# A change to a kernel

A Trainium2 kernel in raw Bass. Each change is traced through the code before it is run; then its result is given, and at the end why.

## The inputs

From the reference program:

~~~python
kernel_name = 'mk_decoder_preln_d1_seqx_r8_9f3df1'
~~~

The reference program's inputs, by name, type and shape:

~~~text
x: float32 [16, 64, 512]
ctx_4096: float32 [16, 64, 512]
L0_attn_Wq: float32 [4096, 512]
L0_attn_bq: float32 [4096]
L0_attn_Wk: float32 [1024, 512]
L0_attn_bk: float32 [1024]
L0_attn_Wv: float32 [1024, 512]
L0_attn_bv: float32 [1024]
L0_attn_Wo: float32 [512, 4096]
L0_attn_M: float32 [8, 128, 128]
L0_attn_z: float32 [8, 128]
L0_xattn_Wq: float32 [512, 4096]
L0_xattn_Wk: float32 [512, 512]
L0_xattn_Wv: float32 [512, 512]
L0_xattn_Wo: float32 [4096, 512]
L0_ffn_router_weight: float32 [64, 512]
L0_ffn_router_bias: float32 [64]
L0_ffn_expert_bias: float32 [64, 512]
~~~

## The kernel

This version passes the check below. Parts that the changes do not touch are left out, as marked.

~~~python
import concourse.bass as bass
from concourse import mybir
from contextlib import ExitStack
def decoder_layer(
    nc: bass.Bass,
    x_in: bass.AP,
    ctx_in: bass.AP,
    attn_Wq: bass.AP,
    attn_bq: bass.AP,
    attn_Wo: bass.AP,
    attn_M: bass.AP,
    attn_z: bass.AP,
# ... lines 13 to 20 left out
):
    F = mybir.dt.float32
    R = mybir.dt.float32r
# ... lines 24 to 27 left out
    B, S, D = x_in.shape
    NT = B * S // P
    KC = D // P
    NTOK = B * S
    HALF = NTOK // 2
    H = attn_Wq.shape[0] // P
    MH = attn_M.shape[0]
    GREP = H // MH
    KV = x_Wk.shape[1] // P
    GH = H // KV
# ... lines 38 to 41 left out
    assert (NT, KC, H, MH, KV, GH, NE) == (8, 4, 32, 8, 4, 8, 64)
    x_tiles = x_in.rearrange("b s d -> (b s) d").rearrange("(t p) d -> p t d", p=P)
    ctx_tiles = ctx_in.rearrange("b s d -> (b s) d").rearrange("(t p) d -> p t d", p=P)
    out_tiles = out.rearrange("b s d -> (b s) d").rearrange("(t p) d -> p t d", p=P)
# ... lines 46 to 53 left out
    keys_dram = nc.dram_tensor("keys_dram", (KV, 2, P, NTOK), F, kind="Internal").ap()
    vals_dram = nc.dram_tensor("vals_dram", (2, NTOK, KV * P), F, kind="Internal").ap()
    q_dram = nc.dram_tensor("q_dram", (KV, NT, P, GH // 2, 2 * P), F, kind="Internal").ap()
    ctx = ExitStack()
    with ctx:
# ... lines 59 to 83 left out
        wofT = sb("wofT", [P, 2, D], R, first)
        memT = sb("memT", [P, 2, P], R, first)
        mem = sb("mem", [P, MH // 2, P], F, first)
        xn = sb("xn", [P, 2, D], F, first)
# ... lines 88 to 93 left out
        resid = sb("resid", [P, NT, D])
# ... lines 95 to 100 left out
        kvout = sb("kvout", [P, D], F, first)
        wofold = sb("wofold", [P, 2, KC, P], F, first)
        spare = sb("spare", [P, D], F, first)
        first.close()
        qbuf = sb("qbuf", [P, 4096])
        oT = sb("oT", [P, 2, GH, P], R)
# ... lines 107 to 111 left out
        wq_raw = sb("wq_raw", [P, KC, 2 * P])
        bank = [ctx.enter_context(nc.psum_tensor(f"bank{i}", [P, 512], F)) for i in range(8)]
        ctxT = regA[:, :, :].rearrange("p a (k n) -> p a k n", k=KC)
        sigT = regA[:, :, :].rearrange("p a (m n) -> p a m n", m=MH)
        memwo = regB[:, :, :].rearrange("p a (m n) -> p a m n", m=MH)
        wo = regA[:, :, :].rearrange("p a (h n) -> p a h n", h=GH)
        tblocks = regC[:, :, :].rearrange("p r (a c n) -> p r a c n", a=2, c=2)
        q_stage = qbuf[:, 0:2048].rearrange("p (f b h s) -> p f b h s", f=2, b=8, h=2)
        q_ring = qbuf[:, 2048:4096].rearrange("p (r j b h s) -> p r j b h s", r=2, j=GH // 2, b=2, h=2)
# ... lines 121 to 123 left out
        def wqaT(a, quad):
            return quarter(2 * a + quad).rearrange("p (m k n) -> p m k n", m=4, k=KC)
        def wkv2(a, w):
            return quarter(2 * w + a).rearrange("p (k n) -> p k n", k=KC)
        def wkv1(a, w):
            return regB[:, a, 2048 * w:2048 * (w + 1)].rearrange("p (k n) -> p k n", k=KC)
# ... lines 130 to 135 left out
        def x_block(kh, half, a):
            return xnT[:, a, kh, half, :, :]
# ... lines 138 to 144 left out
        woa_raw = raw16[:, :].rearrange("p (r o g n) -> p r o g n", r=2, o=KC, g=GREP)
# ... lines 146 to 148 left out
        wo_raw = raw16[:, :].rearrange("p (h n) -> p h n", h=GH)
        wkv_raw = rawk[:, :].rearrange("p (w k n) -> p w k n", w=2, k=KC)
# ... lines 151 to 154 left out
        e_xn = raw16[:, 0:2 * D].rearrange("p (r n) -> p r n", r=2)
        e_xnT = raw16[:, 2 * D:4 * D].rearrange("p (r k n) -> p r k n", r=2, k=KC)
        e_out = raw16[:, 4 * D:6 * D].rearrange("p (r n) -> p r n", r=2)
        def e_late(i):
            return qbuf[:, i * D:(i + 1) * D]
        def e_xn_of(e):
            return e_late(2 * (NT - 1 - e)) if e >= NT - 2 else e_xn[:, e % 2, :]
        def e_out_of(e):
            return e_late(2 * (NT - 1 - e) + 1) if e >= NT - 2 else e_out[:, e % 2, :]
        rout_rows = raw16[0:NE, 5 * D:6 * D]
        expert = raw16[:, 6 * D:7 * D]
        routT = raw16[:, 7 * D:7 * D + KC * NE].rearrange("p (k n) -> p k n", k=KC)
# ... lines 167 to 169 left out
        e_both = e_space[:, 0:2 * D].rearrange("p (a n) -> p a n", a=2)
        e_wT = e_space[:, 2 * D:2 * D + 2 * P].rearrange("p (r n) -> p r n", r=2)
        e_split = e_space[:, 2 * D + 2 * P:2 * D + 4 * P].rearrange("p (r n) -> p r n", r=2)
# ... lines 173 to 240 left out
        pv_done = sem("pv_done")
        oT_hi = sem("oT_hi")
        oT_lo = sem("oT_lo")
# ... lines 244 to 262 left out
        mix_done = sem("mix_done")
        e_weighted = sem("e_weighted")
        e_scaled = sem("e_scaled")
        e_out_ready = sem("e_out_ready")
        out_written = [sem("out_written0"), sem("out_written1")]
# ... lines 268 to 275 left out
        tr_order += [("latent", t) for t in range(NT)]
# ... lines 277 to 284 left out
        def tr(kind, i):
            return tr_order.index((kind, i))
# ... lines 287 to 292 left out
        def tr_bank(k):
# ... lines 294 to 296 left out
            if kind in ("ctx", "latent"):
# ... lines 298 to 304 left out
        def sig_bank(i):
            return bank[5 + i % 2]
        FOLD_BUFFER = (2, 0, 1, 2, 0, 1, 0, 1)
        def fold_raw(m):
            r = FOLD_BUFFER[m]
            return woa_third if r == 2 else woa_raw[:, r, :, :, :]
        def folded(m):
            return fold_raw(m)[:, :, 0, :] if m >= MH - 2 else wofold[:, m % 2, :, :]
        def fold_loads(m):
            return len([j for j in range(m + 1) if FOLD_BUFFER[j] == FOLD_BUFFER[m]])
        def output_in(i):
# ... lines 316 to 323 stand in the diff
            return bank[4] if t % 2 else bank[7]
        PAIRS = KV * GH // 2
        LEAD = 4
        def pair_of(g, t):
            return 4 * g + LEAD + (t + 1) // 2
        def has_pair(g, t):
            return not isinstance(g, int) or pair_of(g, t) < PAIRS
        def follows(p, n):
            return not isinstance(p, int) or p >= n
        def kv_count(slot, n):
            return 16 * len([j for j in range(n) if j % 3 == slot])
# ... lines 335 to 338 left out
        def _(sp):
# ... lines 340 to 360 left out
            for i in range(4):
                if i == 2:
                    load_fold(0)
                if i % 2 == 0:
                    sp.wait_ge(wkv_lo, 2 * i + KC)
                sp.dma_start(wqa_raw[:, 2 * i:2 * i + 2, :], wqa_heads[:, 2 * i:2 * i + 2, :])\
                  .then_inc(wqa_loaded[i], 16)
            for m in range(1, MH):
                if m < 3:
                    sp.wait_ge(tr_done, tr("ctx", 4 * m - 1) + 1)
# ... lines 371 to 373 left out
            sp.wait_ge(tr_done, tr("mem", EARLY - 1) + 1)
            sp.dma_start(mem[:, :, :], mem_heads[:, MH // 2:MH, :]).then_inc(mem_loaded, 16)
            sp.wait_ge(tr_done, tr("wo", MH - 1) + 1)
            load_wkv(0, 1)
            sp.dma_start(wo_raw, wo_rows[:, 0:GH, :]).then_inc(wo_loaded, 16)
# ... lines 379 to 401 left out
            def load_v(g, t):
                for s in range(2):
                    sp.dma_start(v_raw[s * S:(s + 1) * S, t % 2, :, :],
# ... lines 405 to 414 left out
            def step(g, t, last, first_step=False):
# ... lines 416 to 430 left out
                if t == 1 and not last:
                    sp.wait_ge(wo_lo, 8 * g + 8)
                    sp.dma_start(wo_raw, wo_rows[:, bass.ds(8 * g + 8, GH), :]).then_inc(wo_loaded, 16)
# ... lines 434 to 436 left out
                    p = pair_of(g, t)
                    if t % 2 == 0:
                        store_pair(g + (LEAD + t // 2) // 4, (t // 2) % 4, p)
                    elif has_pair(g, t + 4):
                        load_pair(p + 2)
            step(0, 0, False, True)
            with sp.Fori(0, 2) as g:
                for t in range(1, NT):
                    step(g, t, False)
                step(g + 1, 0, False)
# ... lines 447 to 452 stand in the diff
            for t in range(1, NT):
                step(KV - 1, t, True)
                if t >= 4:
                    store(t - 4)
                if t == 1:
                    sp.wait_ge(wo_lo, KV * GH)
                    sp.dma_start(rout_rows, router_w).then_inc(expert_loaded, 16)
                    sp.dma_start(rout_b, router_b.rearrange("(a n) -> a n", a=1).broadcast_to([P, NE]))\
# ... lines 461 to 470 stand in the diff
            nc.gpsimd.memset(ident[:, :], 0.0).then_inc(consts_set, 1)
            pool.wait_ge(consts_set, 2)
            nc.gpsimd.affine_select(out=ident[:, :], in_=ident[:, :], compare_op=ALU.not_equal, fill=1.0,
                                    base=0, pattern=[[-1, P]], channel_multiplier=1).then_inc(consts_set, 1)
            def root(k):
                pool.wait_ge(var_ready, k + 1)
                nc.gpsimd.tensor_tensor(rstd[:, :], vareps[:, :], neg_half[:, 0:1], ALU.pow)\
                    .then_inc(rstd_ready, 1)
            for r in range(2):
                pool.wait_ge(var_ready, r + 1)
                nc.gpsimd.tensor_tensor(x_rstd[:, 4 * r:4 * r + 4], x_vareps[:, 4 * r:4 * r + 4], neg_half[:, :],
                                        ALU.pow).then_inc(rstd_ready, 1)
            for m in range(MH):
                pool.wait_ge(woa_loaded[FOLD_BUFFER[m]], 16 * fold_loads(m))
                w = fold_raw(m)
                nc.gpsimd.tensor_tensor(w[:, :, 0:2, :], w[:, :, 0:2, :], w[:, :, 2:4, :], ALU.add)\
                    .then_inc(fold_half, 1)
                pool.wait_ge(fold_half, m + 1)
                if 2 <= m < MH - 2:
                    pool.wait_ge(tr_done, tr("wo", m - 2) + 1)
                nc.gpsimd.tensor_tensor(folded(m), w[:, :, 0, :], w[:, :, 1, :], ALU.add).then_inc(fold_done, 1)
# ... lines 492 to 495 left out
            def form_sums(p):
# ... lines 497 to 499 left out
                nc.gpsimd.tensor_tensor(raw_part(0, 1), raw_part(0, 1), raw_part(1, 1), ALU.add)\
# ... lines 501 to 513 left out
            def scale_expert(e):
                if e >= 2:
                    pool.wait_ge(out_written[e % 2], 16 * (e // 2))
                pool.wait_ge(e_sum_ready, e + 1)
                nc.gpsimd.tensor_tensor(e_out_of(e), e_xn_of(e), top[:, e % 2, 2, 2:3].broadcast_to([P, D]),
                                        ALU.mult).then_inc(e_weighted, 1)
                pool.wait_ge(e_weighted, e + 1)
                nc.gpsimd.tensor_tensor(e_out_of(e), e_out_of(e), resid[:, e, :], ALU.add).then_inc(e_scaled, 1)
            pool.wait_ge(form_lo, 4 * PAIRS)
            nc.gpsimd.memset(ones, 1.0).then_inc(ones_set, 1)
            for h in range(5, GH):
                pool.wait_ge(wo_hi, GH * (KV - 1) + h + 1)
                pool.wait_ge(wo_lo, GH * (KV - 1) + h)
                nc.gpsimd.tensor_tensor(wo[:, 1, h, :], wo_raw[:, h, :], wo[:, 0, h, :].bitcast(F), ALU.subtract)\
                    .then_inc(wo_lo, 1)
            for t in range(1, NT):
# ... lines 530 to 533 left out
                if t < NT - 1:
                    v_low(KV - 1, t + 1)
# ... lines 536 to 538 left out
        def _(pe):
# ... lines 540 to 550 left out
            def transpose_rows(k, rows):
                tr_free(k)
                for c in range(KC):
                    last = nc.tensor.transpose(tr_bank(k)[:, c * P:(c + 1) * P],
                                               rows[:, c * P:(c + 1) * P], ident[:, :])
                last.then_inc(tr_done, 1)
            def product(k, left, right):
                mm_free(k)
                terms = [(a, b, c) for c in range(KC) for a, b in PARTS]
# ... lines 560 to 563 left out
            def context_transposes(i, tiles=None):
                pe.wait_ge(ctx_loaded[i], 16)
                for t in tiles or (2 * i, 2 * i + 1):
                    transpose_rows(tr("ctx", t), ctx_raw[:, t, :])
            def keys(k, wkv, srcT, half, g):
                product(k,
                        lambda a, c: wkv(a, 1)[:, c, g * P:(g + 1) * P],
                        lambda b, c: srcT(b, c, half * HALF, HALF))
# ... lines 572 to 581 left out
            for t, c in ((0, 0), (0, 1), (1, 0), (1, 1), (0, 2), (1, 2), (0, 3), (1, 3)):
                if (t, c) == (0, 3):
                    context_transposes(1)
                pe.wait_ge(tr_used, tr("ctx", t) + 1)
                pe.wait_ge(wkv_lo, c + 1)
                for i, (a, b) in enumerate(PARTS):
                    last = nc.tensor.matmul(mm_bank(mm("vctx", t))[:, :], ctxT[:, a, c, t * P:(t + 1) * P],
                                            wkv1(b, 0)[:, c, :], start=c == 0 and i == 0,
                                            stop=c == KC - 1 and i == 2)
                if c == KC - 1:
                    last.then_inc(mm_done, 1)
            for t in range(2, NT):
                pe.wait_ge(tr_used, tr("ctx", t) + 1)
# ... lines 595 to 597 left out
            def memory_wq(m):
                if m % 2 == 0:
                    pe.wait_ge(wqa_loaded[m // 2], 16)
                transpose_rows(tr("wqa", m), wqa_raw[:, m, :])
            def x_transposes(t):
                pe.wait_ge(xn_ready, t + 1)
                transpose_rows(tr("x", t), xn[:, t % 2, :])
            def memory_transposes(m):
                k = tr("mem", m)
# ... lines 607 to 610 left out
            def wo_transposes(m):
                k = tr("wo", m)
                pe.wait_ge(fold_done, m + 1)
                tr_free(k)
                for c in range(KC):
# ... lines 616 to 618 left out
            def memory_weights(m):
                k = mm("memwo", m)
                mm_free(k)
                pe.wait_ge(tr_used, tr("wo", m) + 1)
# ... lines 623 to 627 left out
            pe.wait_ge(wkv_lo, 2 * KC)
            for i in range(NT):
# ... lines 630 to 640 left out
                keys(mm("kctx", i), wkv1, ctx_cols, i // KV, i % KV)
            def memory_query(i):
                tile, quad = divmod(i, 2)
                pe.wait_ge(tr_used, tr("wqa", MH - 1 if i else 3) + 1)
# ... lines 645 to 655 left out
            def memory_step(i):
                if i < 2 * NT - 1:
                    memory_query(i)
                if i == 2 * NT - 2:
                    memory_query(i + 1)
                if 1 <= i <= MH - EARLY:
                    memory_weights(i + EARLY - 1)
                if i < MH - EARLY:
                    memory_transposes(i + EARLY)
                if i >= 4:
                    memory_output(i - 4)
                if 2 <= i < 2 * NT + 2:
# ... lines 668 to 674 stand in the diff
            def memory_output(s):
                t, quad = divmod(s, 2)
                pe.wait_ge(sig_lo, s + 1)
                if s < 2:
                    pe.wait_ge(mm_dve, mm_dve_count(mm("memwo", (EARLY, MH)[s] - 1)))
                if quad == 0 and t >= 2:
                    pe.wait_ge(y_used, t - 1)
                for m in range(4 * quad, 4 * quad + 4):
                    for i, (a, b) in enumerate(PARTS):
                        last = nc.tensor.matmul(y_bank(t)[:, :],
                                                sigT[:, a, m, (t % 4) * P:(t % 4 + 1) * P],
                                                memwo[:, b, m, :], start=m == 0 and i == 0,
                                                stop=m == MH - 1 and i == 2)
                if quad:
                    last.then_inc(y_done, 1)
            def latent_transposes(t):
                pe.wait_ge(xn_ready, NT + t + 1)
                transpose_rows(tr("latent", t), xn[:, t % 2, :])
            for i in range(2 * NT + 4):
                memory_step(i)
# ... lines 695 to 702 stand in the diff
            pe.wait_ge(wkv_lo, 4 * KC)
            for i in range(NT):
                keys(mm("klat", i), wkv2, xn_cols, i // KV, i % KV)
            def pair_product(p, k_bank, i, right):
                for j, (c, (a, b)) in enumerate((c, ab) for c in range(2) for ab in PARTS):
                    last = nc.tensor.matmul(k_bank[:, :], forms[:, p[1], a, i, c, :], right(b)[:, c, :],
                                            start=j == 0, stop=j == 5)
                last.then_inc(q_done, 1)
            X, Y, Z = bank[2], bank[3], bank[6]
            def product_1(p):
# ... lines 713 to 756 left out
            def project(g, t, release, heads=range(GH)):
                n = 8 * g + t
                if heads[0] == 0:
                    pe.wait_ge(oT_lo, 2 * n + 2)
                    pe.wait_ge(proj_added, n + 1)
                for h in heads:
                    if t == 0:
                        pe.wait_ge(wo_lo, 8 * g + h + 1)
                    for i, (a, b) in enumerate(PARTS):
                        last = nc.tensor.matmul(bank[7][:, :], oT[:, a, h, :], wo[:, b, h, :],
                                                start=h == 0 and i == 0, stop=h == GH - 1 and i == 2)
                    if release and h < GH - 1:
                        last.then_inc(wo_used, 1)
                    if h == GH - 1:
                        last.then_inc(proj_done, 1)
            def router_transposes():
                pe.wait_ge(expert_loaded, 64)
                pe.wait_ge(q_summed, 7 * PAIRS)
                for c in range(KC):
# ... lines 776 to 778 left out
            def expert_transposes(e):
                if e >= NT - 2:
                    pe.wait_ge(proj_added, 8 * (KV - 1) + e + 2)
# ... lines 782 to 785 left out
                for c in range(KC):
# ... lines 787 to 789 left out
            def router_sums():
                pe.wait_ge(routT_ready, 1)
                pe.wait_ge(ones_set, 1)
                for c in range(KC):
                    nc.tensor.matmul(bank[3][:, NE:2 * NE], ones, routT[:, c, :], start=c == 0, stop=c == KC - 1)
            def expert_logits(e):
# ... lines 796 to 801 left out
                for c in range(KC):
                    last = nc.tensor.matmul(bank[3][:, 0:NE], e_xnT[:, e % 2, c, :], routT[:, c, :],
                                            start=c == 0, stop=c == KC - 1)
                last.then_inc(logits_done, 1)
            def expert_weights(e):
                pe.wait_ge(e_w_ready, e + 1)
                if e:
                    pe.wait_ge(e_wT_ready, e)
                nc.tensor.transpose(weights_bank(e)[:, 0:P], e_split[:, e % 2, :].bitcast(F), ident[:, :])\
                    .then_inc(e_wT_done, 1)
            def expert_mix(e):
                pe.wait_ge(e_wT_ready, e + 1)
                if e == 0:
# ... lines 815 to 822 stand in the diff
                n = 8 * g + t
                pair = (pair_of(g, t), (LEAD + (t + 1) // 2) % 2) if has_pair(g, t) else None
                if first_step:
                    pe.wait_ge(tr_used, tr("latent", NT - 1) + 1)
                    pe.wait_ge(q_kept, LEAD)
                else:
                    pe.wait_ge(q_loaded[t % 2], 16 * (4 * g + (t + 1) // 2))
                pe.wait_ge(k_loaded[t % 4], 16 * (2 * g + t // 4 + 1))
                for bb in range(2):
                    if not first_step:
                        pe.wait_ge(pT_lo, 2 * n - 1 + bb)
                    for p in range(4):
                        last = nc.tensor.matmul(bank[bb][:, p * P:(p + 1) * P],
                                                q_ring[:, t % 2, p, bb, :, :].rearrange("p h s -> p (h s)"),
                                                k_ring[:, t % 4, :, bb * S:(bb + 1) * S],
# ... lines 838 to 847 left out
                divided = not pair and not (last_group and t >= 2)
                front = range(GH - 2) if divided else range(GH)
                if last_group and t == 2:
# ... lines 851 to 856 left out
                if last_group and t >= 2:
                    expert_transposes(t - 2)
                if last_group and t >= 3:
# ... lines 860 to 866 left out
                if last_group and t >= 2:
                    expert_logits(t - 2)
                if last_group and t >= 3:
# ... lines 870 to 876 left out
                elif divided:
                    if t == 0:
                        project(g - 1, 7, True, range(GH - 2, GH))
                    else:
                        project(g, t - 1, False, range(GH - 2, GH))
                pe.wait_ge(v_lo, n + 1)
                for bb in range(2):
# ... lines 884 to 886 left out
                    else:
                        pe.wait_ge(oT_lo, 2 * n - 1 + bb)
# ... lines 889 to 891 left out
                    last.then_inc(pv_done, 1)
            step(0, 0, False, True)
            with pe.Fori(0, 2) as g:
                for t in range(1, NT):
                    step(g, t, False)
                step(g + 1, 0, False)
            for t in range(1, NT):
                step(2, t, False)
            step(3, 0, False)
            for t in range(1, NT):
                step(KV - 1, t, True)
            expert_transposes(NT - 2)
# ... lines 904 to 909 stand in the diff
            expert_weights(NT - 2)
            expert_transposes(NT - 1)
            expert_mix(NT - 2)
            expert_logits(NT - 1)
            expert_weights(NT - 1)
            expert_mix(NT - 1)
        @block.scalar
        def _(act):
            def high(dst, src):
                return nc.scalar.copy(dst, src)
# ... lines 920 to 923 left out
            def direct_high(p, slot):
# ... lines 925 to 927 left out
                high(form_dst(slot, 0, A11), raw_pair(0)).then_inc(form_hi, 1)
            def summed_high(p, slot):
                act.wait_ge(form_summed, 4 * p + 1)
                high(forms[:, slot, 0, S3, :, :], diff[:, :, :]).then_inc(form_hi, 1)
                act.wait_ge(form_summed, 4 * p + 2)
                high(form_dst(slot, 0, S1), raw_pair(1)).then_inc(form_hi, 1)
                act.wait_ge(form_summed, 4 * p + 4)
                high(form_dst(slot, 0, S2), raw_pair(0)).then_inc(form_hi, 1)
# ... lines 936 to 943 left out
            def v_high(g, t):
                act.wait_ge(v_loaded[t % 2], 32 * (4 * g + t // 2 + 1))
                high(v_ring[:, t % 2, :, 0, :], v_raw[:, t % 2, :, :]).then_inc(v_hi, 1)
            def wo_high(g, h):
                high(wo[:, 0, h, :], wo_raw[:, h, :]).then_inc(wo_hi, 1)
            def tr_high(k, dst, src=None):
                act.wait_ge(tr_done, k + 1)
                high(dst, tr_bank(k)[:, :] if src is None else src).then_inc(tr_hi, 1)
            def blocks(k):
                return tr_bank(k)[:, :].rearrange("p (c n) -> p c n", c=KC)
            def half_blocks(k):
                return tr_bank(k)[:, :].rearrange("p (a c n) -> p a c n", a=2, c=2)
            def wkv_high(w, wkv, loads, raw, chunks=range(KC)):
                for c in chunks:
                    if c % 2 == 0:
                        act.wait_ge(wkv_loaded[w][c // 2], 16 * loads)
                    high(wkv(0, w)[:, c, :], wkv_raw[:, raw, c, :]).then_inc(wkv_hi, 1)
            def ctx_high(t):
                tr_high(tr("ctx", t), ctxT[:, 0, :, t * P:(t + 1) * P], blocks(tr("ctx", t)))
# ... lines 963 to 972 left out
            def save_key(k, n, s, i):
                g, half = i % KV, i // KV
                save_kv(k, n, keys_dram[g, s, :, half * HALF:(half + 1) * HALF], True)
# ... lines 976 to 992 left out
            def memory_wq(m):
                tr_high(tr("wqa", m), wqaT(0, m // 4)[:, m % 4, :, :], blocks(tr("wqa", m)))
            def x_high(t):
                tr_high(tr("x", t), xn_tile(0, t), half_blocks(tr("x", t)))
            def memory_rows(m):
                tr_high(tr("mem", m), memT[:, 0, :], tr_bank(tr("mem", m))[:, 0:P])
                tr_high(tr("wo", m), wofT[:, 0, :], tr_bank(tr("wo", m))[:, :])
            def memory_weights(m):
                k = mm("memwo", m)
                act.wait_ge(mm_done, k + 1)
                high(memwo[:, 0, m, :], mm_bank(k)[:, :]).then_inc(mm_act, 1)
# ... lines 1004 to 1020 left out
            def latent_high(t):
                tr_high(tr("latent", t), xn_tile(0, t), half_blocks(tr("latent", t)))
            def memory_step(i):
# ... lines 1024 to 1036 left out
                if i >= 2:
# ... lines 1038 to 1041 left out
                    high(sigT[:, 0, 4 * quad:4 * quad + 4, (tile % 4) * P:(tile % 4 + 1) * P],
                         sig_bank(i - 2)[:, :].rearrange("p (m n) -> p m n", m=4)).then_inc(sig_hi, 1)
                if 1 <= i <= 2 * NT:
                    s = i - 1
                    act.wait_ge(rden_ready, s + 1)
                    for j in range(4):
                        last = nc.scalar.mul(sig[:, s % 3, j * P:(j + 1) * P], sig[:, s % 3, j * P:(j + 1) * P],
                                             rden[:, s % 2, j:j + 1])
                    last.then_inc(sig_scaled, 1)
            for i in range(2 * NT + 4):
                if i < 2 * NT + 2:
# ... lines 1053 to 1059 stand in the diff
            def save_latent_values(t):
                save_kv(mm("vlat", t), 16 + t, vals_dram[1, t * P:(t + 1) * P, :])
            def t_high(r):
                act.wait_ge(t_summed, (5, 7, 6, 8)[r])
# ... lines 1064 to 1072 stand in the diff
                    direct_high(0, 0)
                if t == 7:
                    summed_high(0, 0)
            for i in range(NT):
                save_key(mm("klat", i), 24 + i, 1, i)
                if i in (1, 2):
                    t_high(i - 1)
                if i == 4:
                    direct_high(1, 1)
            for r in (2, 3):
                t_high(r)
            for p in range(LEAD + 1):
# ... lines 1085 to 1090 left out
                for h in range(2 * p, min(2 * p + 2, GH)):
# ... lines 1092 to 1097 left out
            def save_expert_xn(e):
# ... lines 1099 to 1101 left out
                nc.scalar.copy(e_xnT[:, e % 2, :, :], bank[6][:, :].rearrange("p (k n) -> p k n", k=KC))\
                    .then_inc(e_xnT_ready, 1)
            def save_expert_weights(e):
                act.wait_ge(e_wT_done, e + 1)
                if e >= 2:
                    act.wait_ge(mix_done, e - 1)
                nc.scalar.copy(e_wT[:, e % 2, :], weights_bank(e)[:, 0:P]).then_inc(e_wT_ready, 1)
            def expert_high():
                act.wait_ge(expert_loaded, 64)
                act.wait_ge(q_done, 7 * PAIRS)
                high(e_both[:, 0, :], expert).then_inc(expert_hi, 1)
            def expert_exp(e):
                act.wait_ge(e_max_ready, e + 1)
                nc.scalar.activation(small[:, e % 2, 1, :], small[:, e % 2, 0, :], ACT.Exp,
                                     bias=top[:, e % 2, 1, 0:1], accum_out=top[:, e % 2, 2, 0:1])\
                    .then_inc(e_exp_done, 1)
            def step(g, t, last_group, first_step=False):
# ... lines 1119 to 1132 left out
                if not (last_group and t == 7):
                    if not first_step:
                        act.wait_ge(pv_done, 2 * n)
# ... lines 1136 to 1138 left out
                if t == 0 and not first_step:
                    act.wait_ge(wo_loaded, 16 * g + 16)
                    for h in range(4):
                        act.wait_ge(wo_used, (GH - 1) * (g - 1) + h + 1)
                        wo_high(g, h)
                if last_group and t == 2:
                    expert_high()
                if last_group and t >= 2:
                    save_expert_xn(t - 2)
                if last_group and t >= 3:
                    save_expert_weights(t - 3)
                for bb in range(2):
                    act.wait_ge(pT_done, 2 * n + bb + 1)
                    if not first_step:
                        act.wait_ge(pv_done, 2 * n - 1 + bb)
                    high(pT[:, bb, 0, :], bank[bb][:, :]).then_inc(pT_hi, 1)
                if t == 0 and not first_step and pair is None:
# ... lines 1156 to 1165 stand in the diff
                    for h in range(4 if pair is not None else 6, GH):
# ... lines 1167 to 1173 stand in the diff
                for t in range(1, NT):
                    step(g, t, False)
                step(g + 1, 0, False)
            for t in range(1, NT):
                step(2, t, False)
            step(3, 0, False)
# ... lines 1180 to 1185 stand in the diff
            save_expert_xn(NT - 1)
            expert_exp(NT - 1)
            save_expert_weights(NT - 1)
        @block.vector
        def _(dve):
            steps = [0]
            def settled(ins):
                steps[0] += 1
                ins.then_inc(dve_step, 1)
                dve.wait_ge(dve_step, steps[0])
            def low(dst, src, high):
                return nc.vector.tensor_tensor(dst, src, high.bitcast(F), ALU.subtract)
            def blocks(k):
                return tr_bank(k)[:, :].rearrange("p (c n) -> p c n", c=KC)
            def half_blocks(k):
                return tr_bank(k)[:, :].rearrange("p (a c n) -> p a c n", a=2, c=2)
            def tr_low(k, dst, src, high):
                dve.wait_ge(tr_hi, k + 1)
                low(dst, src, high).then_inc(tr_used, 1)
            def moments(src):
                settled(nc.vector.bn_stats(stats[:, :], src))
                settled(nc.vector.bn_aggr(meanvar[:, :], stats[:, :]))
                nc.vector.tensor_scalar(vareps[:, :], meanvar[:, 1:2], LN_EPS, None, ALU.add)\
# ... lines 1209 to 1216 left out
            def wkv_low(w, wkv, n, raw, chunks=range(KC)):
                for c in chunks:
                    dve.wait_ge(wkv_hi, n + c + 1)
                    low(wkv(1, w)[:, c, :], wkv_raw[:, raw, c, :], wkv(0, w)[:, c, :]).then_inc(wkv_lo, 1)
            for t in range(NT):
                cols = slice(t * P, (t + 1) * P)
                tr_low(tr("ctx", t), ctxT[:, 1, :, cols], blocks(tr("ctx", t)), ctxT[:, 0, :, cols])
                if t < 2:
                    wkv_low(0, wkv1, 0, 0, (2 * t, 2 * t + 1))
            def x_moments(r):
# ... lines 1227 to 1234 left out
                nc.vector.tensor_scalar(x_vareps[:, 4 * r:4 * r + 4], x_meanvar[:, 4 * r:4 * r + 4, 1], LN_EPS, None,
                                        ALU.add).then_inc(var_ready, 1)
            def norm_x(t):
                dve.wait_ge(rstd_ready, t // 4 + 1)
                if t >= 2:
                    dve.wait_ge(tr_done, tr("x", t - 2) + 1)
# ... lines 1241 to 1243 left out
            wkv_low(1, wkv1, KC, 1)
            def x_low(k, t):
                tr_low(k, xn_tile(1, t), half_blocks(k), xn_tile(0, t))
            def memory_wq(m):
                tr_low(tr("wqa", m), wqaT(1, m // 4)[:, m % 4, :, :], blocks(tr("wqa", m)),
                       wqaT(0, m // 4)[:, m % 4, :, :])
            def memory_rows(m):
                tr_low(tr("mem", m), memT[:, 1, :], tr_bank(tr("mem", m))[:, 0:P], memT[:, 0, :])
                tr_low(tr("wo", m), wofT[:, 1, :], tr_bank(tr("wo", m))[:, :], wofT[:, 0, :])
            def memory_weights(m):
                k = mm("memwo", m)
                dve.wait_ge(mm_act, mm_act_count(k))
                low(memwo[:, 1, m, :], mm_bank(k)[:, :], memwo[:, 0, m, :]).then_inc(mm_dve, 1)
# ... lines 1257 to 1259 left out
            for i in range(NT):
                if i == 0:
                    x_low(tr("x", 0), 0)
                if i + 2 < NT:
                    norm_x(i + 2)
                if i + 1 < NT:
                    x_low(tr("x", i + 1), i + 1)
# ... lines 1267 to 1274 left out
            def memory_step(i):
                quad = i % 2
                if i < 2 * NT:
# ... lines 1278 to 1281 left out
                    nc.vector.tensor_tensor(qb[:, :].rearrange("p (m n) -> p m n", m=4),
                                            mm_bank(k)[:, :].rearrange("p (m n) -> p m n", m=4),
                                            bq_all[:, 4 * quad:4 * quad + 4, :], ALU.add).then_inc(mm_dve, 1)
                if 1 <= i <= 2 * NT:
# ... lines 1286 to 1292 left out
                    for j in range(4):
                        head = slice(j * P, (j + 1) * P)
# ... lines 1295 to 1300 left out
                    settled(nc.vector.tensor_scalar(r, r, DEN_EPS, None, ALU.add))
# ... lines 1302 to 1306 left out
                if i < 2 * NT:
# ... lines 1308 to 1312 left out
                    nc.vector.scalar_tensor_tensor(out=sig[:, i % 3, :], in0=qb[:, :], scalar=0.0,
                                                   in1=qneg, op0=ALU.max, op1=ALU.add)\
                        .then_inc(sig_ready, 1)
                if i >= 2:
                    tile, quad = divmod(i - 2, 2)
                    place = (slice(4 * quad, 4 * quad + 4), slice((tile % 4) * P, (tile % 4 + 1) * P))
                    dve.wait_ge(sig_hi, i - 1)
                    low(sigT[:, 1, place[0], place[1]], sig_bank(i - 2)[:, :].rearrange("p (m n) -> p m n", m=4),
                        sigT[:, 0, place[0], place[1]]).then_inc(sig_lo, 1)
            def add_memory(t):
                dve.wait_ge(y_done, t + 1)
                nc.vector.tensor_tensor(resid[:, t, :], resid[:, t, :], y_bank(t)[:, :], ALU.add)\
                    .then_inc(y_used, 1)
                dve.wait_ge(y_used, t + 1)
                if t >= 2:
                    dve.wait_ge(tr_done, tr("latent", t - 2) + 1)
                normalise(2 + t, resid[:, t, :], xn[:, t % 2, :], xn_ready)
            dve.wait_ge(rows_loaded, 32)
            dve.wait_ge(kv_written[1], kv_count(1, 16))
            for i in range(2 * NT + 4):
                if i < 2 * NT + 2:
                    memory_step(i)
                if i == 2 * NT:
# ... lines 1336 to 1349 stand in the diff
                hi, lo = whole(kh, half)
                nc.vector.tensor_tensor(sums[:, r, :, :], hi, lo, ALU.add).then_inc(t_summed, 1)
            def block_difference(r, left, right):
                nc.vector.tensor_tensor(sums[:, r, :, :], sums[:, left, :, :], sums[:, right, :, :], ALU.subtract)\
                    .then_inc(t_summed, 1)
            def t_low(r):
                dve.wait_ge(t_hi, r + 1)
                k = (T1, T2, 3, T4)[r]
                low(t_block(k, 1), sums[:, r, :, :], t_block(k, 0)).then_inc(t_lo, 1)
            def form_dst(slot, a, i):
                return forms[:, slot, a, i:i + 2, :, :].rearrange("p i c n -> p (i c) n")
            def direct_low(p, slot):
                dve.wait_ge(form_hi, 4 * p + 1)
                low(form_dst(slot, 1, A11), wq_raw[:, :, 0:P], form_dst(slot, 0, A11)).then_inc(form_lo, 1)
            def summed_low(p, slot):
                dve.wait_ge(form_hi, 4 * p + 2)
                low(forms[:, slot, 1, S3, :, :], diff[:, :, :], forms[:, slot, 0, S3, :, :]).then_inc(form_lo, 1)
                dve.wait_ge(form_hi, 4 * p + 3)
                low(form_dst(slot, 1, S1), wq_raw[:, :, P:2 * P], form_dst(slot, 0, S1)).then_inc(form_lo, 1)
                dve.wait_ge(form_hi, 4 * p + 4)
                low(form_dst(slot, 1, S2), wq_raw[:, :, 0:P], form_dst(slot, 0, S2)).then_inc(form_lo, 1)
            def sum_into(dst, left, k_bank):
                nc.vector.tensor_tensor(dst, left, k_bank, ALU.add).then_inc(q_summed, 1)
            def staged(half, head):
                return q_stage[:, half, :, head, :]
            def by_batch(rows):
                return rows[:, :].rearrange("p (b s) -> p b s", b=8)
# ... lines 1377 to 1408 left out
            def v_low(g, t):
                dve.wait_ge(v_hi, 8 * g + t + 1)
                low(v_ring[:, t % 2, :, 1, :], v_raw[:, t % 2, :, :], v_ring[:, t % 2, :, 0, :]).then_inc(v_lo, 1)
            def wo_low(g, h):
                dve.wait_ge(wo_hi, 8 * g + h + 1)
                low(wo[:, 1, h, :], wo_raw[:, h, :], wo[:, 0, h, :]).then_inc(wo_lo, 1)
            dve.wait_ge(tr_used, len(tr_order))
            for r, (kh, half) in enumerate(((0, 0), (1, 1), (0, 1), (1, 0))):
                block_sum(r, kh, half)
# ... lines 1418 to 1449 left out
            def save_router():
                dve.wait_ge(routT_done, 1)
                nc.vector.tensor_copy(routT, bank[3][:, 0:KC * NE].rearrange("p (k n) -> p k n", k=KC))\
                    .then_inc(routT_ready, 1)
            def expert_moments(e):
                dve.wait_ge(proj_added, 8 * (KV - 1) + e + 2)
                moments(resid[:, e, :])
            def expert_rows(e):
# ... lines 1458 to 1460 left out
                if 2 <= e < NT - 2:
                    dve.wait_ge(e_tr_done, e - 1)
                    dve.wait_ge(e_scaled, e - 1)
# ... lines 1464 to 1469 left out
            def expert_low():
                dve.wait_ge(expert_hi, 1)
                low(e_both[:, 1, :], expert, e_both[:, 0, :]).then_inc(expert_lo, 1)
            def expert_max(e):
# ... lines 1474 to 1478 left out
                if e < NT - 2:
                    nc.vector.tensor_tensor(logits, bank[3][:, 0:NE], rout_b, ALU.add).then_inc(logits_saved, 1)
                    dve.wait_ge(logits_saved, e + 1)
                else:
# ... lines 1483 to 1486 left out
                    settled(nc.vector.scalar_tensor_tensor(out=logits, in0=small[:, r, 4, :],
                                                           scalar=top[:, r, 1, 2:3], in1=rout_b,
                                                           op0=ALU.mult, op1=ALU.add))
# ... lines 1490 to 1507 left out
                                               op0=ALU.mult, op1=ALU.subtract).then_inc(e_w_ready, 1)
                nc.vector.tensor_tensor(top[:, r, 2, 2:3], top[:, r, 3, 0:1], rsum, ALU.mult)\
                    .then_inc(e_sum_ready, 1)
            def scale_expert(e):
                if 2 <= e < NT - 2:
                    dve.wait_ge(out_written[e % 2], 16 * (e // 2))
                dve.wait_ge(e_sum_ready, e + 1)
                nc.vector.scalar_tensor_tensor(out=e_out_of(e), in0=e_xn_of(e),
                                               scalar=top[:, e % 2, 2, 2:3], in1=resid[:, e, :],
                                               op0=ALU.mult, op1=ALU.add).then_inc(e_scaled, 1)
# ... lines 1518 to 1525 stand in the diff
                nc.vector.tensor_tensor(rows, rows, bank[7][:, :], ALU.add).then_inc(proj_added, 1)
            def step(g, t, last_group, first_step=False):
                n = 8 * g + t
                for bb in range(2):
                    dve.wait_ge(scores_done, 2 * n + bb + 1)
                    nc.vector.tensor_reduce(negmax[:, bb, :], bank[bb][:, :].rearrange("p (c n) -> p c n", c=4),
                                            axis=AX, op=ALU.max, negate=True).then_inc(negmax_ready, 1)
                if last_group and t == 2:
                    save_router()
                if last_group and t >= 2:
                    expert_moments(t - 2)
                    if t >= 4:
                        add_mix(t - 4)
# ... lines 1539 to 1558 left out
                if not last_group:
# ... lines 1560 to 1570 left out
                for bb in range(2):
                    dve.wait_ge(pT_hi, 2 * n + bb + 1)
                    low(pT[:, bb, 1, :], bank[bb][:, :], pT[:, bb, 0, :]).then_inc(pT_lo, 1)
# ... lines 1574 to 1577 left out
                        wo_low(g, h)
                if last_group and t == 2:
                    expert_low()
                if last_group and t >= 2:
                    expert_max(t - 2)
                if p is not None:
                    if t % 2:
                        sum_11(p)
                        sum_u3(p)
                    else:
# ... lines 1588 to 1598 stand in the diff
                if last_group and t == NT - 1:
                    expert_moments(t - 1)
                if last_group and t >= 2:
                    expert_top(t - 2)
            step(0, 0, False, True)
            with dve.Fori(0, 2) as g:
                for t in range(1, NT):
                    step(g, t, False)
                step(g + 1, 0, False)
            for t in range(1, NT):
                step(2, t, False)
            step(3, 0, False)
            for t in range(1, NT):
                step(KV - 1, t, True)
# ... lines 1613 to 1615 left out
            add_mix(NT - 4)
            scale_expert(NT - 3)
            expert_top(NT - 2)
            scale_expert(NT - 2)
            add_mix(NT - 3)
            dve.wait_ge(proj_done, KV * NT)
            nc.vector.tensor_tensor(resid[:, NT - 1, :], resid[:, NT - 1, :], bank[7][:, :], ALU.add)\
                .then_inc(proj_added, 1)
            expert_moments(NT - 1)
            add_mix(NT - 2)
            keep_norm(NT - 1)
            expert_max(NT - 1)
            expert_top(NT - 1)
# ... lines 1629 to 1635 stand in the diff
def kernel(**inputs):
    import numpy as _np
    import concourse.bacc as _bacc
    from concourse import mybir as _mybir
    from concourse.bass_utils import run_bass_kernel_spmd as _run
    nc = _bacc.Bacc("TRN2", target_bir_lowering=False, num_devices=1)
    arrays, args = {}, []
    for name in _INS:
        a = _np.ascontiguousarray(inputs[name])
        arrays[f"in_{name}"] = a
# ... lines 1646 to 1651 left out
~~~

## The check

Each version is built for the chip and then run in the instruction-level simulator with its race detector on. The run must end, and the outputs must be finite and agree with the reference within bounds. A version can fail by a data race, a semaphore race, a deadlock, NaN or inf, wrong values, a read of memory that it has not written, or a refusal by the build. The simulator fills memory that was never written with NaN and refuses most reads of bytes that still belong to an earlier tile. The race detector takes semaphore waits and drains, with what follows from them, as order. Queue order serves between TensorE's matmuls and transposes, except in the row-tile case below; on another engine it does not order a compute instruction's write after an earlier compute instruction's read, whatever the distance. It also counts as data races, when nothing orders them, two engines on one PSUM bank and 32-partition quadrant, reads included; two matmuls from different row tiles of one tiling mode into one bank and quadrant; and two Pool instructions in which different Q7 cores both read or both write the same 16 partitions, the cores being counted from each operand's start partition. A wait on an engine's compute instruction covers its earlier compute instructions. Most reads of SBUF or PSUM bytes last written under another tensor's name are refused, padding included.

## Change 1, to the kernel above

~~~diff
--- before.py
+++ after.py
@@ -316,8 +316,6 @@
             return (i - 4) // 2 if i >= 4 and (i - 4) % 2 else None
         def weights_bank(e):
             return bank[4] if e >= NT - 3 else bank[3]
-        def mix_bank(e):
-            return bank[0] if e == NT - 1 else bank[2]
         def rows_of(e):
             return resid[:, e, :] if e >= NT - 2 else e_xn_of(e)
         def y_bank(t):
@@ -447,6 +445,12 @@
             for t in range(1, NT):
                 step(2, t, False)
             step(3, 0, False)
+            def store_last():
+                for half in range(2):
+                    sp.wait_ge(e_out_ready, NT + half)
+                    cols = slice(half * (D // 2), (half + 1) * (D // 2))
+                    sp.dma_start(out_tiles[:, NT - 1, cols], e_out_of(NT - 1)[:, cols])\
+                      .then_inc(out_written[1], 16)
             def store(t):
                 sp.wait_ge(e_out_ready, t + 1)
                 sp.dma_start(out_tiles[:, t, :], e_out_of(t)).then_inc(out_written[t % 2], 16)
@@ -461,10 +465,11 @@
                       .then_inc(expert_loaded, 16)
                     for part in range(2):
                         sp.dma_start(expert[part * NE:(part + 1) * NE, :], expert_b).then_inc(expert_loaded, 16)
-            for t in range(NT - 4, NT):
+            for t in range(NT - 4, NT - 1):
                 store(t)
+            store_last()
             for r in range(2):
-                sp.wait_ge(out_written[r], 16 * NT // 2)
+                sp.wait_ge(out_written[r], 16 * (NT // 2 + r))
         @block.gpsimd
         def _(pool):
             nc.gpsimd.memset(neg_half[:, :], -0.5).then_inc(consts_set, 1)
@@ -668,7 +673,7 @@
                     sig_transposes(i - 2)
                 if i < MH - EARLY:
                     wo_transposes(i + EARLY)
-                if output_in(i) and i != 2 * NT + 1:
+                if output_in(i) and i < 2 * NT:
                     latent_transposes(output_in(i) - 1)
                 if i == 2 * NT + 2:
                     latent_transposes(output_in(i - 1) - 1)
@@ -695,8 +700,8 @@
             pe.wait_ge(wkv_lo, 3 * KC)
             for t in range(4):
                 values(mm("vlat", t), wkv2, xn_cols, t)
-                if t == 1:
-                    latent_transposes(NT - 1)
+                if t in (0, 2):
+                    latent_transposes(NT - 2 + t // 2)
             for t in range(4, NT):
                 pe.wait_ge(tr_used, tr("latent", t) + 1)
                 values(mm("vlat", t), wkv2, xn_cols, t)
@@ -815,8 +820,16 @@
                     pe.wait_ge(expert_lo, 1)
                 if 0 < e < NT - 1:
                     pe.wait_ge(e_out_ready, e)
+                if e == NT - 1:
+                    for half in range(2):
+                        cols = slice(half * (D // 2), (half + 1) * (D // 2))
+                        for a in range(2):
+                            last = nc.tensor.matmul(bank[half][:, 0:D // 2], e_wT[:, e % 2, :], e_both[:, a, cols],
+                                                    start=a == 0, stop=a == 1)
+                        last.then_inc(mix_done, 1)
+                    return
                 for a in range(2):
-                    last = nc.tensor.matmul(mix_bank(e)[:, :], e_wT[:, e % 2, :], e_both[:, a, :],
+                    last = nc.tensor.matmul(bank[2][:, :], e_wT[:, e % 2, :], e_both[:, a, :],
                                             start=a == 0, stop=a == 1)
                 last.then_inc(mix_done, 1)
             def step(g, t, last_group, first_step=False):
@@ -904,6 +917,7 @@
             project(KV - 1, NT - 1, False, range(2))
             expert_logits(NT - 2)
             expert_weights(NT - 3)
+            pe.wait_ge(oT_lo, 2 * KV * NT + 2)
             project(KV - 1, NT - 1, False, range(2, 5))
             expert_mix(NT - 3)
             project(KV - 1, NT - 1, False, range(5, GH))
@@ -1053,7 +1067,7 @@
                     memory_step(i)
                 if i in (2 * NT, 2 * NT + 1):
                     wkv_high(0, wkv2, 2, 1, (2 * (i % 2), 2 * (i % 2) + 1))
-                if output_in(i) and i != 2 * NT + 1:
+                if output_in(i) and i < 2 * NT:
                     latent_high(output_in(i) - 1)
                 if i == 2 * NT + 2:
                     latent_high(output_in(i - 1) - 1)
@@ -1064,9 +1078,9 @@
                 high(t_block((T1, T2, 3, T4)[r], 0), sums[:, r, :, :]).then_inc(t_hi, 1)
             for t in range(NT):
                 save_latent_values(t)
+                if t in (0, 2):
+                    latent_high(NT - 2 + t // 2)
                 if t == 1:
-                    latent_high(NT - 1)
-                if t == 2:
                     wkv_high(1, wkv2, 2, 0)
                 if t == 4:
                     act.wait_ge(wkv_lo, 4 * KC)
@@ -1156,10 +1170,21 @@
                     act.wait_ge(proj_done, 8 * g)
                     for h in range(4, 6):
                         wo_high(g, h)
-                for bb in range(2):
-                    act.wait_ge(pv_done, 2 * n + bb + 1)
-                    high(oT[:, 0, :, bb * S:(bb + 1) * S],
-                         bank[4 + bb][:, :].rearrange("p (h s) -> p h s", h=GH)).then_inc(oT_hi, 1)
+                if last_group and t == NT - 1:
+                    for part in range(2):
+                        heads = slice(part * GH // 2, (part + 1) * GH // 2)
+                        for bb in range(2):
+                            act.wait_ge(pv_done, 2 * n + bb + 1)
+                            if part:
+                                act.wait_ge(oT_lo, 2 * n + bb + 1)
+                            high(oT[:, 0, heads, bb * S:(bb + 1) * S],
+                                 bank[4 + bb][:, :].rearrange("p (h s) -> p h s", h=GH)[:, heads, :])\
+                                .then_inc(oT_hi, 1)
+                else:
+                    for bb in range(2):
+                        act.wait_ge(pv_done, 2 * n + bb + 1)
+                        high(oT[:, 0, :, bb * S:(bb + 1) * S],
+                             bank[4 + bb][:, :].rearrange("p (h s) -> p h s", h=GH)).then_inc(oT_hi, 1)
                 if t == 0 and not first_step:
                     if pair is not None:
                         act.wait_ge(proj_done, 8 * g)
@@ -1167,7 +1192,7 @@
                         wo_high(g, h)
                 if t % 2 == 0 and has_pair(g, t + 3):
                     direct_high(pair + 2, (slot + 1) % 2)
-                if last_group and t >= 2:
+                if last_group and 2 <= t < NT - 1:
                     expert_exp(t - 2)
             step(0, 0, False, True)
             with act.Fori(0, 2) as g:
@@ -1180,6 +1205,7 @@
             for t in range(1, NT):
                 step(KV - 1, t, True)
             save_expert_xn(NT - 2)
+            expert_exp(NT - 3)
             save_expert_weights(NT - 3)
             expert_exp(NT - 2)
             save_expert_weights(NT - 2)
@@ -1336,14 +1362,15 @@
                     add_memory(output_in(i - 1))
                 if i in (2 * NT, 2 * NT + 1):
                     wkv_low(0, wkv2, 2 * KC, 1, (2 * (i % 2), 2 * (i % 2) + 1))
-                if output_in(i) and i != 2 * NT + 1:
+                if output_in(i) and i < 2 * NT:
                     x_low(tr("latent", output_in(i) - 1), output_in(i) - 1)
                 if i == 2 * NT + 2:
                     x_low(tr("latent", output_in(i - 1) - 1), output_in(i - 1) - 1)
                 if output_in(i) is not None and i != 2 * NT - 1:
                     add_memory(output_in(i))
+            x_low(tr("latent", NT - 2), NT - 2)
+            wkv_low(1, wkv2, 3 * KC, 0)
             x_low(tr("latent", NT - 1), NT - 1)
-            wkv_low(1, wkv2, 3 * KC, 0)
             def whole(kh, half):
                 return (x_block(kh, half, 0).bitcast(F), x_block(kh, half, 1).bitcast(F))
             def block_sum(r, kh, half):
@@ -1518,8 +1545,14 @@
             def add_mix(e):
                 dve.wait_ge(e_scaled, e + 1)
                 dve.wait_ge(mix_done, e + 1)
-                nc.vector.tensor_tensor(e_out_of(e), e_out_of(e), mix_bank(e)[:, :], ALU.add)\
+                nc.vector.tensor_tensor(e_out_of(e), e_out_of(e), bank[2][:, :], ALU.add)\
                     .then_inc(e_out_ready, 1)
+            def add_last_mix():
+                dve.wait_ge(e_scaled, NT)
+                for half in range(2):
+                    dve.wait_ge(mix_done, NT + half)
+                    rows = e_out_of(NT - 1)[:, half * (D // 2):(half + 1) * (D // 2)]
+                    nc.vector.tensor_tensor(rows, rows, bank[half][:, 0:D // 2], ALU.add).then_inc(e_out_ready, 1)
             def add_projection(n, t):
                 dve.wait_ge(proj_done, n)
                 rows = resid[:, (t - 1) % NT, :]
@@ -1588,11 +1621,13 @@
                         sum_22(p)
                         sum_u4(p)
                         sum_12(p)
-                for bb in range(2):
-                    dve.wait_ge(oT_hi, 2 * n + bb + 1)
-                    cols = slice(bb * S, (bb + 1) * S)
-                    low(oT[:, 1, :, cols], bank[4 + bb][:, :].rearrange("p (h s) -> p h s", h=GH),
-                        oT[:, 0, :, cols]).then_inc(oT_lo, 1)
+                for part in range(2 if last_group and t == NT - 1 else 1):
+                    for bb in range(2):
+                        dve.wait_ge(oT_hi, 2 * n + 2 * part + bb + 1)
+                        heads = slice(part * GH // 2, (part + 1) * GH // 2) if last_group and t == NT - 1 else slice(0, GH)
+                        cols = slice(bb * S, (bb + 1) * S)
+                        low(oT[:, 1, heads, cols], bank[4 + bb][:, :].rearrange("p (h s) -> p h s", h=GH)[:, heads, :],
+                            oT[:, 0, heads, cols]).then_inc(oT_lo, 1)
                 if t == 0 and not first_step and p is not None:
                     for h in range(4, GH):
                         wo_low(g, h)
@@ -1629,7 +1664,7 @@
             expert_rows(NT - 1)
             dve.wait_ge(e_xn_ready, NT)
             scale_expert(NT - 1)
-            add_mix(NT - 1)
+            add_last_mix()
 _INS = ["x", "ctx_4096", "L0_attn_Wq", "L0_attn_bq", "L0_attn_Wo", "L0_attn_M", "L0_attn_z",
         "L0_xattn_Wq", "L0_xattn_Wk", "L0_xattn_Wv", "L0_xattn_Wo",
         "L0_ffn_router_weight", "L0_ffn_router_bias", "L0_ffn_expert_bias"]
~~~

### Trace

1. Hunks in the diff's order.
   - `mix_bank` is removed.
   - SP: `store_last` writes tile 7 in two column halves, waiting on `e_out_ready` NT+half. The final `out_written[r]` target becomes 16*(NT//2+r).
   - PE memory loop: latent transposes stay only for i<16 and i=18. Latents 6 and 7 move after `vlat` 0 and 2.
   - PE `expert_mix(7)`: two 256-column products into banks 0 and 1, with two `mix_done` increments.
   - PE tail: a wait on `oT_lo` 2*KV*NT+2.
   - ACT: the same latent moves, and `wkv_high(1, ...)` one save earlier. The last step's `oT` copy is split by heads, and `expert_exp(5)` moves after `save_expert_xn(6)`.
   - DVE: x_low(6), wkv_low, x_low(7) after the loop; `add_last_mix`; `oT` lows in two parts.

2. Store counts. `store` runs t=0..3 inside the steps, then 4, 5, 6, then `store_last`. Odd tiles 1, 3, 5 give 48 and the two halves give 32, so 80 = 16*(4+1). Even tiles give 64 = 16*4. Could two DMAs in flight on `out_written[1]` satisfy an early wait? The intermediate waits end at 16*(e//2), at most 32 for e=5, and store(5) needs add_mix(5), which follows that scale. After that only the full total of 80 is awaited.

3. `e_out_ready` and `mix_done`. add_mix 0..6 brings `e_out_ready` to 7. `add_last_mix` brings 8, then 9, and `store_last` waits for 8 and 9. `mix_done` is 7 after mix(6), then 8 and 9, and `dve.wait_ge(mix_done, NT + half)` matches. `save_expert_weights(7)` waits for `mix_done` 6, which is unaffected. Half 0 and half 1 of `e_out_of(7)` are disjoint columns of qbuf, and scale_expert(7) is closed by `e_scaled` NT.

4. Bank 1 is a new target for mix(7). Its last readers are the ACT high and the DVE low of `pT` with bb=1 in step (3,7). The DVE low waits `pT_hi`, and later on the DVE queue come the `oT` lows. PE waits `oT_lo` 64 in `project(3,7)` and later 66, so both readers are finished before mix(7). For bank 0 the same wait serves. While DVE reads bank 0 for half 0, PE writes bank 1, a different bank. For e<7, bank 2 is what `mix_bank` returned, and `pe.wait_ge(e_out_ready, e)` still guards it.

5. Split `oT`, n=31. ACT part 0 waits `pv_done` 63 and 64 and raises `oT_hi` to 63 and 64. DVE waits 63 and 64 and raises `oT_lo` to 63 and 64. ACT part 1 waits `oT_lo` 63, then 64, so it reads bank 4 only after DVE's part 0 read of bank 4, and bank 5 likewise. It raises `oT_hi` to 65 and 66. DVE part 1 waits 2*31+2+bb+1 = 65, 66. The counts agree, and no two engines read one bank together. There is no cycle, since every wait points to an earlier part.

6. Does PE read heads too early? `project(..., range(2))` waits 2n+2 = 64, meaning heads 0..3 are complete in both halves. Heads 2 to 4 follow the new wait 2*4*8+2 = 66, so head 4 is ready. ACT's part 1 writes heads 4..7, disjoint from heads 0 and 1.

7. `expert_weights(5)` writes bank 4 (e>=NT-3) and stands before the new wait, when only 64 is assured. Can it collide with the reads of heads 4..7 still in bank 4? It waits `e_w_ready` 6, raised in DVE `expert_top(5)`. In DVE step 7 that call comes after all four `oT` lows, and the wait covers earlier DVE instructions. Those lows waited `oT_hi` 66, so ACT's reads are covered as well. The write is ordered.

8. Deadlock through the moved `expert_exp(5)`. ACT now does save_expert_xn(6) first, which needs PE `expert_transposes(6)`, which waits `proj_added` 32. DVE itself needs 32 in `expert_moments(6)`, ahead of `expert_top(5)`, so the increment does not depend on the exponent. PE issues those transposes before `project(3,7)` and before `expert_weights(5)`. Then ACT runs exp(5), DVE runs top(5), PE runs weights(5), and ACT saves them. The chain has no loop in the printed lines; lines 782 to 785 are left out.

9. Latent order. `output_in` gives 7→1, 9→2, ..., 15→5, 17→6, 19→7. The loop now does latents 0..4 at i=7..15 and 5 at i=18, then 6 and 7, on PE, ACT and DVE alike. The `tr_order` sequence holds. add_memory(7) at i=19 writes xn slot 1 after `tr_done` of latent 5, already issued at i=18.

10. Queue orders after the loop.
    - PE: v0, L6, v1, v2, L7, v3.
    - ACT: save0, L6, save1, wkv, save2, L7.
    - DVE: L6, wkv, L7.

    L6 waits `xn_ready` 15 (add_memory(6), i=17) and L7 waits 16 (add_memory(7), i=19, before x_low(6)). Even with one product bank, v2 would need only save1, which precedes wkv. No cycle appears, though the load that fills `wkv_raw` stands in left-out lines.

11. values(0..3) have no printed tr_used wait. Are those low parts ready now that L6 no longer precedes v0? `pe.wait_ge(wkv_lo, 3 * KC)` is met by DVE's wkv_low at i=17, after x_low of latents 0..4 on the same queue. Tiles 4..7 wait explicitly.

12. wkv_high(1) writes `quarter(2)` and wkv_low writes `quarter(3)`, formerly wqaT. PE's last memory_query ran at i=14. ACT's save0 follows `vlat` 0's product, later on PE, so the reads are finished.

13. v0 now starts without L6's wait on add_memory(6). That wait could matter only if `vlat` 0 used bank 7, the `y_bank(6)`. The `mm_bank` and `mm_free` lines are left out, so it stays an open point. The aliasing of xn with later tensors rests on left-out lines too.

14. Operands: 256-column matmuls inside one bank, ACT and DVE reading PSUM, and 128-partition DMAs are all legal.

15. No printed line yields a fault. The riskiest new access is the PE write of bank 4 in `expert_weights(5)` beside the second part of the `oT` copy, closed by `pe.wait_ge(e_w_ready, e + 1)` together with the order of DVE step 7. The residual doubt lies in the left-out bank choice for `vlat`. The forecast is a pass.

Verdict before the run: it passes the check (chance of passing: 85 in 100).

### Result

The version passed the check. It also gave the right result on a Trainium2 chip.

## Why change 1 passed

A near version failed with a data race:

~~~text
PsumBankConflict: PSUM bank conflict (core 0): Activation READ(bank4) and the earlier DVE READ(bank4) both use PSUM bank 4, partitions 0-31, and nothing orders them: the earlier instruction is DVE instruction #956 and engine Activation is only synchronized with DVE instructions through #950.
Prior Instruction I-8108 : DVE TensorTensor wait:S[oT_hi]>=63 out=[dt.float32r@oT_set+1024:[[2048, 128], [128, 4], [1, 64]]] in=[dt.float32@bank4_set:[[512, 128], [1, 256]], dt.float32@oT_set:[[2048, 128], [128, 4], [1, 64]]] op=AluOpType.subtract  update:S[oT_lo]++1
[cut]
~~~

From that version to this one:

~~~diff
--- before.py
+++ after.py
@@ -1176,4 +1176,6 @@
                         for bb in range(2):
                             act.wait_ge(pv_done, 2 * n + bb + 1)
+                            if part:
+                                act.wait_ge(oT_lo, 2 * n + bb + 1)
                             high(oT[:, 0, heads, bb * S:(bb + 1) * S],
                                  bank[4 + bb][:, :].rearrange("p (h s) -> p h s", h=GH)[:, heads, :])\
~~~

The easiest place to break is the last step's copy of `bank[4 + bb]` into `oT` in two head halves. Each bank is now read by ACT, then DVE, then ACT again, then DVE. What keeps ACT's second read apart from DVE's first is `if part:` with `act.wait_ge(oT_lo, 2 * n + bb + 1)`. At n = 31 it asks for 63 before bank 4 and 64 before bank 5, the counts that DVE's part 0 lows raise. DVE's part 1 lows wait for `oT_hi` 65 and 66.

The near version lacks exactly those two lines. Its message names the pair: DVE `wait:S[oT_hi]>=63`, reading 256 columns of bank 4, against an Activation read of bank 4, with Activation synchronized only through DVE #950 while the read is #956. In the near version ACT's second read waits only on `pv_done`, which PE raises, so nothing there waits for DVE's part 0 read.

The rule, in the message and in the Trainium skill's PSUM page, is that two engines on one bank and quadrant collide, reads against reads included. The kernel before the change read each of these two banks once per engine in a step for this copy, with DVE behind `oT_hi`, so no second ACT read within the step existed there. The passing version also ran correctly on the chip; the near version's chip behaviour is not run.

The trace in hindsight. The forecast was right. Step 5 decided it: ACT part 1 "reads bank 4 only after DVE's part 0 read of bank 4", with recounted values 63, 64, 65, 66, is the order whose removal failed. Step 15 calls the write in `expert_weights(5)` the riskiest new access, though the diff leaves that write and its bank as they were and only the second `oT` part beside it is new; its closing recounts, but the near run broke at the pair in step 5. Steps 8, 10, 12 and 13 lean on left-out lines (782 to 785, `wkv_raw` loads, `save_kv`, `mm_bank` and `mm_free`), and step 7 on the unprinted head of `expert_top`. The pass settles the open doubt about the `vlat` bank choice for this checker, and the correct chip run shows no harm there.

To carry over. When a PSUM evacuation by two engines is split into parts, check that the first engine's second read of a bank waits for the other engine's first read of it, since read against read also counts as a conflict.
